# A change to a kernel

A Trainium2 kernel in Tile. Each change is traced through the code before it is run; then its result is given, and at the end why.

## The inputs

From the reference program:

~~~python
kernel_name = 'mk_adaln_d1_jaxref_r8_e7a46e'
~~~

The reference program's inputs, by name, type and shape:

~~~text
L0_attn_x: float32 [4, 512, 256]
L0_attn_wq: float32 [2048, 256]
L0_attn_wk: float32 [2048, 256]
L0_attn_wv: float32 [2048, 256]
L0_attn_wo: float32 [256, 2048]
L0_attn_q_norm_w: float32 [128]
L0_attn_k_norm_w: float32 [128]
L0_attn_rope_cos: float32 [256, 64]
L0_attn_rope_sin: float32 [256, 64]
L0_ffn_gate_weight: float32 [64, 256]
L0_ffn_Wg: float32 [64, 176, 256]
L0_ffn_Wu: float32 [64, 176, 256]
L0_ffn_Wd: float32 [64, 256, 176]
L0_ffn_Sg: float32 [352, 256]
L0_ffn_Su: float32 [352, 256]
L0_ffn_Sd: float32 [256, 352]
L0_c: float32 [4, 256]
L0_wmod: float32 [256, 1536]
~~~

## The kernel

This version passes the check below.

~~~python
from contextlib import ExitStack
import concourse.bass as bass
import concourse.tile as tile
from concourse import mybir
from concourse._compat import with_exitstack
from concourse.masks import make_identity, make_upper_triangular
F32 = mybir.dt.float32
I32 = mybir.dt.int32
U32 = mybir.dt.uint32
AF = mybir.ActivationFunctionType
ALU = mybir.AluOpType
AX = mybir.AxisListType
PSUM = bass.MemoryType.PSUM
DRAM = bass.MemoryType.DRAM
P = 128
B, T, D = 4, 512, 256
NT = B * T
KC = D // P
NI = T // P
H, HD = 16, 128
HG = 4
NG = H // HG
SOFTCAP = 50.0
EPS_RMS = 1e-6
EPS_LN = 1e-5
E, M, CAP, TOPK = 64, 176, 96, 6
EG, TOPG = 8, 3
EPG = E // EG
MC, MP = 2, 88
MS = 352
MS_CHUNKS = [(0, 128), (128, 128), (256, 96)]
GA, SB, CB, GB = 0, 1, 2, 3
MANUAL = {mybir.EngineType.PE, mybir.EngineType.Activation, mybir.EngineType.DVE, mybir.EngineType.Pool}
@with_exitstack
def adaln_attention_moe(ctx: ExitStack, tc: tile.TileContext, x, wq, wk, wv, wo, qkw, rope,
                        gate, wgu, wd, sgu, sd, c, wmod, out):
    nc = tc.nc
    const = ctx.enter_context(tc.tile_pool(name="const", bufs=1))
    psum = ctx.enter_context(tc.tile_pool(name="psum", bufs=2, space=PSUM))
    dram = ctx.enter_context(tc.tile_pool(name="dram", bufs=1, space=DRAM))
    def bank(tag):
        return psum.tile([P, 512], F32, tag=tag, name=f"ps_{tag}")
    h2_d = dram.tile([NT, D], F32, name="h2_d")
    y_d = dram.tile([E * CAP, D], F32, name="y_d")
    mod_d = dram.tile([1, B * 4 * D], F32, name="mod_d")
    ident = const.tile([P, P], F32, name="ident")
    make_identity(nc, ident)
    ones = const.tile([P, P], F32, name="ones")
    nc.gpsimd.memset(ones, 1.0)
    tri = const.tile([P, P], F32, name="tri")
    make_upper_triangular(nc, tri, val=1.0, diag=False)
    mhalf = const.tile([P, 2 * HG], F32, name="mhalf")
    nc.gpsimd.memset(mhalf, -0.5)
    before = const.tile([P, EG, EG], F32, name="before")
    nc.gpsimd.memset(before, 1.0)
    nc.gpsimd.affine_select(out=before, in_=before, pattern=[[1, EG], [-1, EG]], compare_op=ALU.is_gt,
                            fill=0.0, base=0, channel_multiplier=0)
    def iota(shape, start, step, name):
        t = const.tile(shape, F32, name=name)
        nc.gpsimd.iota(t, pattern=[[step, shape[1]]], base=start, channel_multiplier=0,
                       allow_small_or_imprecise_dtypes=True)
        return t
    expert_id = iota([P, E], 0, 1, "expert_id")
    expert_base = iota([P, E], 0, CAP, "expert_base")
    from_end = iota([E, T], NT, -1, "from_end")
    from_start = iota([E, T], 1, 1, "from_start")
    x_sb = const.tile([P, B * NI, D], F32, name="x_sb")
    hT = const.tile([P, KC, NT], F32, name="hT")
    mods = const.tile([P, B, 4, D], F32, name="mods")
    saT = const.tile([P, KC, B], F32, name="saT")
    caT = const.tile([P, KC, B], F32, name="caT")
    g_qk = const.tile([P, H], F32, name="g_qk")
    gate_sb = const.tile([P, KC, E], F32, name="gate_sb")
    cum = const.tile([P, B * NI + 1, E], F32, name="cum")
    key = const.tile([E, NT], F32, name="key")
    lasts = const.tile([E, B], F32, name="lasts")
    w_tok = const.tile([P, B * NI, 8], F32, name="w_tok")
    slot_tok = const.tile([P, B * NI, TOPK], I32, name="slot_tok")
    def load_x(b, eng=nc.sync):
        eng.dma_start(out=x_sb[:, b * NI:(b + 1) * NI, :], in_=x[b].rearrange("(i p) d -> p i d", p=P))
    load_x(0)
    nc.gpsimd.memset(cum[:, 0, :], 0.0)
    def rsqrt(pool, src, scale, eps, n, name):
        v = pool.tile([P, n], F32, tag=f"{name}v", name=f"{name}v")
        r = pool.tile([P, n], F32, tag=f"{name}r", name=f"{name}r")
        nc.gpsimd.tensor_scalar(v, src, scale, eps, ALU.mult, ALU.add)
        nc.gpsimd.tensor_tensor(r, v, mhalf[:, :n], ALU.pow)
        return r
    def statistics(pool, b):
        st = pool.tile([P, NI, 6], F32, tag="st", name="st")
        mv = pool.tile([P, NI, 2], F32, tag="mv", name="mv")
        for i in range(NI):
            nc.vector.bn_stats(st[:, i, :], x_sb[:, b * NI + i, :])
            nc.vector.bn_aggr(mv[:, i, :], st[:, i, :])
        return mv, rsqrt(pool, mv[:, :, 1], 1.0, EPS_LN, NI, "ln")
    def normalized(pool, b, mv, r):
        xn = pool.tile([P, NI, D], F32, tag="xn", name="xn")
        for i in range(NI):
            nc.vector.tensor_scalar(xn[:, i, :], x_sb[:, b * NI + i, :], mv[:, i, 0:1], r[:, i:i + 1],
                                    ALU.subtract, ALU.mult)
        return xn
    def transposed(src, k):
        ps = bank("tr")
        for i in range(NI):
            nc.tensor.transpose(ps[:, i * P:(i + 1) * P], src[:, i, k * P:(k + 1) * P], ident)
        return ps
    with ExitStack() as att:
        att.enter_context(tc.manual_schedule(engines=MANUAL))
        wp = att.enter_context(tc.tile_pool(name="w_att", bufs=2))
        ln = att.enter_context(tc.tile_pool(name="ln", bufs=1))
        tokp = att.enter_context(tc.tile_pool(name="tok", bufs=2))
        qkp = att.enter_context(tc.tile_pool(name="qk", bufs=2))
        vp = att.enter_context(tc.tile_pool(name="v", bufs=1))
        esp = att.enter_context(tc.tile_pool(name="es", bufs=2))
        smp = att.enter_context(tc.tile_pool(name="small", bufs=4))
        steps = [(b, g) for b in range(B) for g in range(NG)]
        NS = len(steps)
        NU = NS * HG
        weights = {}
        def load_weights(n, names):
            for name in names:
                src = {"q": wq, "k": wk, "v": wv, "o": wo}[name]
                t = wp.tile(list(src.shape[1:]), F32, tag=f"w{name}", name=f"w{name}")
                nc.sync.dma_start(out=t, in_=src[steps[n][1]])
                weights[n, name] = t
        v_tiles = []
        for n in range(2):
            t = vp.tile([P, NI, HG, HD + 1], F32, name=f"v_{n}")
            nc.gpsimd.memset(t[:, :, :, HD:HD + 1], 1.0)
            v_tiles.append(t)
        def attention_input(b):
            xn = normalized(ln, b, *statistics(ln, b))
            yield
            for k in range(KC):
                nc.vector.tensor_scalar(hT[:, k, b * T:(b + 1) * T], transposed(xn, k),
                                        caT[:, k, b:b + 1], saT[:, k, b:b + 1], ALU.mult, ALU.add)
            yield
        qkT = {}
        held = {}
        def product(u, name):
            n, i = divmod(u, HG)
            lo = steps[n][0] * T + i * P
            ps = bank("mm")
            for k in range(KC):
                nc.tensor.matmul(ps, hT[:, k, lo:lo + P], weights[n, name][:, k, :], start=(k == 0), stop=(k == KC - 1))
            return ps
        def project_qk(u):
            ss = smp.tile([P, 2 * HG], F32, tag="ss", name="ss")
            both = []
            for j, name in enumerate("qk"):
                ps = product(u, name)
                t = tokp.tile([P, HG * HD], F32, tag=f"tok{name}", name=f"tok{name}")
                sq = smp.tile([P, HG * HD], F32, tag="sq", name="sq", bufs=2)
                nc.scalar.copy(t, ps)
                nc.scalar.activation(sq, t, AF.Square)
                nc.vector.tensor_reduce(ss[:, j * HG:(j + 1) * HG], sq.rearrange("p (h d) -> p h d", d=HD), AX.X, ALU.add)
                both.append(t)
            held[u] = both, rsqrt(smp, ss, 1.0 / HD, EPS_RMS, 2 * HG, "rms")
        def scale_qk(u):
            both, r = held[u]
            for j, t in enumerate(both):
                tv = t.rearrange("p (h d) -> p h d", d=HD)
                nc.vector.tensor_mul(tv, tv, r[:, j * HG:(j + 1) * HG].unsqueeze(2).to_broadcast([P, HG, HD]))
        def project_v(u):
            n, i = divmod(u, HG)
            nc.vector.tensor_copy(v_tiles[n % 2][:, i, :, 0:HD], product(u, "v").rearrange("p (h d) -> p h d", d=HD))
        def transpose_qk(u):
            n, i = divmod(u, HG)
            g = steps[n][1]
            if i == 0:
                qkT[n] = [qkp.tile([P, HG, T], F32, tag=f"{name}T", name=f"{name}T") for name in "qk"]
            both, _ = held.pop(u)
            for j, t in enumerate(both):
                ps = bank("tr")
                for h in range(HG):
                    nc.tensor.transpose(ps[:, h * P:(h + 1) * P], t[:, h * HD:(h + 1) * HD], ident)
                pv = ps.rearrange("p (h t) -> p h t", t=P)
                dst = qkT[n][j][:, :, i * P:(i + 1) * P]
                if j == 0:
                    nc.scalar.copy(dst, pv)
                else:
                    gb = g_qk[:, g * HG:(g + 1) * HG].unsqueeze(2).to_broadcast([P, HG, P])
                    nc.vector.tensor_mul(dst, pv, gb)
        base = {0: 0, 1: 512, 3: 896, 2: 1024}
        es_of, at_of, attnT = {}, {}, {}
        def scores(u):
            n, h = divmod(u, HG)
            qT, kT = (t[:, h, :] for t in qkT[n])
            es = es_of[u] = esp.tile([P, 3 * 512], F32, tag="es", name="es")
            for js in ((0,), (1, 3), (2,)):
                ps = bank("sc")
                at = 0
                for j in js:
                    nc.tensor.matmul(ps[:, at:at + T - j * P], kT[:, j * P:(j + 1) * P], qT[:, j * P:],
                                     start=True, stop=True)
                    at += T - j * P
                nc.scalar.activation(es[:, base[js[0]]:base[js[0]] + at], ps[:, :at], AF.Tanh,
                                     scale=HD ** -0.5 / SOFTCAP)
            nc.scalar.activation(es[:, :1280], es[:, :1280], AF.Exp, scale=SOFTCAP)
            dg = es.rearrange("p (a q) -> p a q", q=512)[:, :, 0:P]
            nc.gpsimd.affine_select(out=dg, in_=dg, pattern=[[0, 3], [1, P]], compare_op=ALU.is_ge, fill=0.0,
                                    base=0, channel_multiplier=-1)
            d3 = es[:, base[3]:base[3] + P]
            nc.gpsimd.affine_select(out=d3, in_=d3, pattern=[[1, P]], compare_op=ALU.is_ge, fill=0.0,
                                    base=0, channel_multiplier=-1)
        def attend(u):
            n, h = divmod(u, HG)
            es = es_of.pop(u)
            at = at_of[u] = avp.tile([P, NI, HD], F32, tag="attn", name="attn")
            for half in range(2):
                ps = bank("av")
                pv = ps[:, :2 * (HD + 1)].rearrange("p (i d) -> p i d", d=HD + 1)
                for i2 in range(2):
                    i = 2 * half + i2
                    for j in range(i + 1):
                        lo = base[j] + (i - j) * P
                        nc.tensor.matmul(pv[:, i2, :], es[:, lo:lo + P], v_tiles[n % 2][:, j, h, :],
                                         start=(j == 0), stop=(j == i))
                rd = smp.tile([P, 2, 1], F32, tag="rd", name="rd")
                nc.vector.reciprocal(rd, pv[:, :, HD:HD + 1])
                nc.vector.tensor_mul(at[:, 2 * half:2 * half + 2, :], pv[:, :, 0:HD], rd.to_broadcast([P, 2, HD]))
        def transpose_attn(u):
            n, h = divmod(u, HG)
            if h == 0:
                attnT[n] = avp.tile([P, HG, T], F32, tag="attnT", name="attnT", bufs=1)
            at = at_of.pop(u)
            ps = bank("tr")
            for i in range(NI):
                nc.tensor.transpose(ps[:, i * P:(i + 1) * P], at[:, i, :], ident)
            nc.vector.tensor_copy(attnT[n][:, h, :], ps)
        def project_out(n):
            b = steps[n][0]
            for i in range(NI):
                ps = bank("mm")
                for h in range(HG):
                    nc.tensor.matmul(ps[:, :D], attnT[n][:, h, i * P:(i + 1) * P], weights[n, "o"][:, h, :],
                                     start=(h == 0), stop=(h == HG - 1))
                t = smp.tile([P, D], F32, tag="yo", name="yo", bufs=2)
                nc.vector.tensor_mul(t, ps[:, :D], mods[:, b, GA, :])
                nc.vector.tensor_add(x_sb[:, b * NI + i, :], x_sb[:, b * NI + i, :], t)
        def route(b):
            mv, r = statistics(ln, b)
            yield
            xn = normalized(ln, b, mv, r)
            yield
            nc.vector.tensor_mul(xn, xn, mods[:, b, CB:CB + 1, :].to_broadcast([P, NI, D]))
            nc.vector.tensor_add(xn, xn, mods[:, b, SB:SB + 1, :].to_broadcast([P, NI, D]))
            nc.sync.dma_start(out=h2_d[b * T:(b + 1) * T, :].rearrange("(i p) d -> p i d", p=P), in_=xn)
            yield
            for k in range(KC):
                nc.scalar.copy(hT[:, k, b * T:(b + 1) * T], transposed(xn, k))
            yield
            ps = bank("mm")
            lg = ps[:, :NI * E].rearrange("p (i e) -> p i e", e=E)
            for i in range(NI):
                for k in range(KC):
                    nc.tensor.matmul(lg[:, i, :], hT[:, k, b * T + i * P:b * T + (i + 1) * P], gate_sb[:, k, :],
                                     start=(k == 0), stop=(k == KC - 1))
            s = rt.tile([P, NI, E], F32, name="s")
            t1 = rt.tile([P, NI], F32, name="t1")
            nc.vector.tensor_reduce(t1, lg, AX.X, ALU.max)
            nc.vector.tensor_sub(s, lg, t1.unsqueeze(2).to_broadcast([P, NI, E]))
            nc.scalar.activation(s, s, AF.Exp)
            yield
            nc.vector.tensor_reduce(t1, s, AX.X, ALU.add)
            nc.vector.reciprocal(t1, t1)
            nc.vector.tensor_mul(s, s, t1.unsqueeze(2).to_broadcast([P, NI, E]))
            gs = rt.tile([P, NI, EG], F32, name="gs")
            nc.vector.tensor_reduce(gs, s.rearrange("p i (g e) -> p i g e", e=EPG), AX.X, ALU.max)
            yield
            gt = rt.tile([P, NI, EG, EG], F32, name="gt")
            eq = rt.tile([P, NI, EG, EG], F32, name="eq")
            other = gs.unsqueeze(2).to_broadcast([P, NI, EG, EG])
            own = gs.unsqueeze(3).to_broadcast([P, NI, EG, EG])
            nc.vector.tensor_tensor(gt, other, own, ALU.is_gt)
            nc.vector.tensor_tensor(eq, other, own, ALU.is_equal)
            nc.vector.tensor_mul(eq, eq, before.unsqueeze(1).to_broadcast([P, NI, EG, EG]))
            nc.vector.tensor_add(gt, gt, eq)
            gm = rt.tile([P, NI * EG], F32, name="gm")
            nc.vector.tensor_reduce(gm, gt.rearrange("p i g k -> p (i g) k"), AX.X, ALU.add)
            nc.vector.tensor_scalar(gm, gm, TOPG - 0.5, None, ALU.is_lt)
            sg = s.rearrange("p i (g e) -> p (i g) e", e=EPG)
            nc.vector.tensor_mul(sg, sg, gm.unsqueeze(2).to_broadcast([P, NI * EG, EPG]))
            yield
            ix = rt.tile([P, NI, 8], U32, name="ix")
            for i in range(NI):
                nc.vector.max(w_tok[:, b * NI + i, :], s[:, i, :])
                nc.vector.max_index(ix[:, i, :], w_tok[:, b * NI + i, :], s[:, i, :])
            ixf = rt.tile([P, NI, 8], F32, name="ixf")
            nc.vector.tensor_copy(ixf, ix)
            yield
            one_hot = rt.tile([P, NI, TOPK, E], F32, name="one_hot")
            for i in range(NI):
                nc.vector.tensor_tensor(one_hot[:, i], expert_id.unsqueeze(1).to_broadcast([P, TOPK, E]),
                                        ixf[:, i, 0:TOPK].unsqueeze(2).to_broadcast([P, TOPK, E]), ALU.is_equal)
            yield
            mask = rt.tile([P, NI, E], F32, name="mask")
            nc.vector.tensor_reduce(mask, one_hot.rearrange("p i k e -> p i e k"), AX.X, ALU.add)
            yield
            for i in range(NI):
                nc.vector.tensor_add(cum[:, b * NI + i + 1, :], cum[:, b * NI + i, :], mask[:, i, :])
            yield
            pp = bank("mm")
            nc.tensor.matmul(pp[:, :NI * E], tri, mask.rearrange("p i e -> p (i e)"), start=True, stop=False)
            nc.tensor.matmul(pp[:, :NI * E], ones, cum[:, b * NI:(b + 1) * NI, :].rearrange("p i e -> p (i e)"),
                             start=False, stop=True)
            slot = rt.tile([P, NI, E], F32, name="slot")
            nc.vector.tensor_scalar(slot.rearrange("p i e -> p (i e)"), pp[:, :NI * E], float(CAP - 1), None, ALU.min)
            nc.vector.tensor_add(slot, slot, expert_base.unsqueeze(1).to_broadcast([P, NI, E]))
            yield
            nc.vector.tensor_mul(one_hot, one_hot, slot.unsqueeze(2).to_broadcast([P, NI, TOPK, E]))
            sf = rt.tile([P, NI, TOPK], F32, name="sf")
            nc.vector.tensor_reduce(sf, one_hot, AX.X, ALU.add)
            nc.vector.tensor_copy(slot_tok[:, b * NI:(b + 1) * NI, :], sf)
            yield
            mt = bank("tr")
            for i in range(NI):
                nc.tensor.transpose(mt[:E, i * P:(i + 1) * P], mask[:, i, :], ident)
            nc.vector.scalar_tensor_tensor(key[:, b * T:(b + 1) * T], from_end, float(-b * T), mt[:E, :],
                                           ALU.add, ALU.mult)
            tl = rt.tile([E, T], F32, name="tl")
            nc.vector.scalar_tensor_tensor(tl, from_start, float(b * T), mt[:E, :], ALU.add, ALU.mult)
            nc.vector.tensor_reduce(lasts[:, b:b + 1], tl, AX.X, ALU.max)
            yield
        queue = []
        def pieces(u):
            b, at = divmod(u - NG * HG - 1, NG * HG)
            if at == 0 and 0 <= b < B - 1:
                queue.append(route(b))
            b, at = divmod(u + 10, NG * HG)
            if at == 0 and 0 < b < B:
                queue.insert(0, attention_input(b))
            while queue and next(queue[0], queue) is queue:
                queue.pop(0)
        mod = ExitStack()
        mp = mod.enter_context(tc.tile_pool(name="mod", bufs=1))
        c_sb = mp.tile([P, KC, B], F32, name="c_sb")
        nc.scalar.dma_start(out=c_sb, in_=c)
        wm = mp.tile([P, KC, 6 * D], F32, name="wm")
        nc.scalar.dma_start(out=wm[:, :, :2 * D], in_=wmod[:, :, :2 * D])
        load_weights(0, "qkvo")
        load_weights(1, "o")
        qkw_sb = mp.tile([P, 2], F32, name="qkw_sb")
        nc.scalar.dma_start(out=qkw_sb, in_=qkw)
        rope_sb = mp.tile([P, 2, H], F32, name="rope_sb")
        nc.scalar.dma_start(out=rope_sb, in_=rope)
        nc.scalar.dma_start(out=wm[:, :, 2 * D:], in_=wmod[:, :, 2 * D:])
        nc.scalar.dma_start(out=gate_sb, in_=gate)
        for b in range(1, B):
            load_x(b, nc.scalar)
        sil = mp.tile([P, KC, B], F32, name="sil")
        nc.scalar.activation(sil, c_sb, AF.Exp, scale=-1.0)
        nc.vector.tensor_scalar(sil, sil, 1.0, None, ALU.add)
        nc.vector.reciprocal(sil, sil)
        nc.vector.tensor_mul(sil, sil, c_sb)
        first = attention_input(0)
        next(first)
        ps = bank("mm")
        for j in range(4):
            for k in range(KC):
                nc.tensor.matmul(ps[:, j * B:(j + 1) * B], wm[:, k, j * P:(j + 1) * P], sil[:, k, :],
                                 start=(k == 0), stop=(k == KC - 1))
        psv = ps[:, :4 * B].rearrange("p (j b) -> p j b", b=B)
        nc.vector.tensor_copy(saT, psv[:, 0:2, :])
        nc.vector.tensor_scalar(caT, psv[:, 2:4, :], 1.0, None, ALU.add)
        next(first)
        rsq = mp.tile([P, 2, H], F32, name="rope_sq")
        nc.vector.tensor_mul(rsq, rope_sb, rope_sb)
        nc.vector.tensor_add(g_qk, rsq[:, 0, :], rsq[:, 1, :])
        nc.vector.tensor_scalar(g_qk, g_qk, qkw_sb[:, 0:1], qkw_sb[:, 1:2], ALU.mult, ALU.mult)
        def modulation():
            rows = mp.tile([B, 4, D], F32, name="rows")
            for n in range(2):
                ps = bank("av")
                for k in range(KC):
                    nc.tensor.matmul(ps[:B, :], sil[:, k, :], wm[:, k, (1 + n) * 512:(2 + n) * 512],
                                     start=(k == 0), stop=(k == KC - 1))
                nc.vector.tensor_copy(rows[:, 2 * n:2 * n + 2, :], ps[:B, :].rearrange("p (j d) -> p j d", d=D))
            nc.vector.tensor_scalar(rows[:, CB, :], rows[:, CB, :], 1.0, None, ALU.add)
            a = mp.tile([B, D], F32, name="gabs")
            s = mp.tile([B, D], F32, name="gsign")
            for j in (GA, GB):
                g = rows[:, j, :]
                nc.vector.scalar_tensor_tensor(a, g, -1.0, g, ALU.mult, ALU.max)
                nc.vector.tensor_scalar(a, a, 0.25, None, ALU.max)
                nc.vector.tensor_scalar(s, g, 0.0, 2.0, ALU.is_ge, ALU.mult)
                nc.vector.scalar_tensor_tensor(g, s, -1.0, a, ALU.add, ALU.mult)
            nc.scalar.dma_start(out=mod_d.rearrange("a (b n) -> (a b) n", b=B), in_=rows.rearrange("b j d -> b (j d)"))
            nc.scalar.dma_start(out=mods.rearrange("p b j d -> p (b j d)"), in_=mod_d.to_broadcast([P, B * 4 * D]))
        modulation()
        mod.close()
        rt = att.enter_context(tc.tile_pool(name="route", bufs=1))
        avp = att.enter_context(tc.tile_pool(name="av", bufs=2))
        for u in range(-HG, NU + 2):
            p, s, a, t = u + HG, u, u - 1, u - 2
            if 0 <= p < NU:
                n, i = divmod(p, HG)
                if i == 0 and n + 1 < NS:
                    load_weights(n + 1, "qkv")
                project_qk(p)
                if u < 0:
                    project_v(p)
            if 0 <= t < NU:
                transpose_attn(t)
            if -HG < u <= 0:
                scale_qk(p - 1)
                transpose_qk(p - 1)
            if 0 <= s < NU:
                scores(s)
            if u >= 0 and p < NU:
                scale_qk(p)
            if 0 <= a < NU:
                attend(a)
            if u >= 0 and p < NU:
                project_v(p)
            if t >= 0 and t % HG == HG - 1:
                project_out(t // HG)
                if t // HG + 2 < NS:
                    load_weights(t // HG + 2, "o")
            if u >= 0 and p < NU:
                transpose_qk(p)
            pieces(u)
        while queue:
            pieces(NU + 2)
        for _ in route(B - 1):
            pass
    wexp = ctx.enter_context(tc.tile_pool(name="w_exp", bufs=5))
    ffn = ctx.enter_context(tc.tile_pool(name="ffn", bufs=1))
    work = ctx.enter_context(tc.tile_pool(name="work", bufs=3))
    sgu_sb = ffn.tile([P, KC, 2, MS], F32, name="sgu_sb")
    nc.sync.dma_start(out=sgu_sb, in_=sgu)
    sd_sb = ffn.tile([P, len(MS_CHUNKS), D], F32, name="sd_sb")
    for ci, (lo, m) in enumerate(MS_CHUNKS):
        nc.sync.dma_start(out=sd_sb[:m, ci, :], in_=sd[lo:lo + m, :])
    def load_experts(e2):
        a = wexp.tile([P, 2, KC, 2, M], F32, tag="wgu", name="wgu")
        nc.sync.dma_start(out=a, in_=wgu[2 * e2:2 * e2 + 2].rearrange("e p k g m -> p e k g m"))
        d = wexp.tile([MP, 2, MC, D], F32, tag="wd", name="wd")
        nc.sync.dma_start(out=d, in_=wd[2 * e2:2 * e2 + 2].rearrange("e p c d -> p e c d"))
        return a, d
    ysh = ffn.tile([P, B * NI, D], F32, name="ysh")
    key2 = ffn.tile([E, NT], F32, name="key2")
    top = ffn.tile([E, CAP], F32, name="top")
    def top_round(r):
        src, dst = (key, key2) if r % 2 == 0 else (key2, key)
        nc.vector.max(top[:, 8 * r:8 * r + 8], src)
        if 8 * (r + 1) < CAP:
            nc.vector.match_replace(dst, top[:, 8 * r:8 * r + 8], src, 0.0)
    def shared(b):
        hs = work.tile([P, len(MS_CHUNKS), T], F32, tag="hs", name="hs", bufs=2)
        for ci, (lo, m) in enumerate(MS_CHUNKS):
            pg, pu = bank("mm"), bank("sc")
            for gi, ps in enumerate((pg, pu)):
                for k in range(KC):
                    nc.tensor.matmul(ps[:m, :], sgu_sb[:, k, gi, lo:lo + m], hT[:, k, b * T:(b + 1) * T],
                                     start=(k == 0), stop=(k == KC - 1))
            sg = work.tile([P, T], F32, tag="sg", name="sg")
            nc.scalar.activation(sg[:m, :], pg[:m, :], AF.Silu)
            nc.vector.tensor_mul(hs[:m, ci, :], sg[:m, :], pu[:m, :])
        for i in range(NI):
            ps = bank("av")
            for ci, (lo, m) in enumerate(MS_CHUNKS):
                nc.tensor.matmul(ps[:, :D], hs[:m, ci, i * P:(i + 1) * P], sd_sb[:m, ci, :],
                                 start=(ci == 0), stop=(ci == len(MS_CHUNKS) - 1))
            nc.scalar.copy(ysh[:, b * NI + i, :], ps[:, :D])
    for r in range(CAP // 8):
        top_round(r)
        if r % 3 == 1:
            shared(r // 3)
    tab = ffn.tile([E, CAP], F32, name="tab")
    last = ffn.tile([E, 1], F32, name="last")
    nc.vector.tensor_scalar(tab, top, -1.0, float(NT), ALU.mult, ALU.add)
    nc.vector.tensor_scalar(tab, tab, float(NT - 1), None, ALU.min)
    nc.vector.tensor_reduce(last, lasts, AX.X, ALU.max)
    nc.vector.tensor_scalar(tab[:, CAP - 1:CAP], last, -1.0, 0.0, ALU.add, ALU.max)
    ps = bank("tr")
    nc.tensor.transpose(ps[:CAP, :E], tab, ident[:E, :E])
    tab_i = ffn.tile([CAP, E], I32, name="tab_i")
    nc.vector.tensor_copy(tab_i, ps[:CAP, :E])
    for e in range(E):
        if e % 2 == 0:
            a, d = load_experts(e // 2)
        xe = work.tile([CAP, D], F32, tag="xe", name="xe", bufs=6)
        nc.gpsimd.indirect_dma_start(out=xe, out_offset=None, in_=h2_d,
                                     in_offset=bass.IndirectOffsetOnAxis(ap=tab_i[:, e:e + 1], axis=0))
        ps = bank("tr")
        for k in range(KC):
            nc.tensor.transpose(ps[:, k * CAP:(k + 1) * CAP], xe[:, k * P:(k + 1) * P], ident[:CAP, :CAP])
        xT = work.tile([P, KC, CAP], F32, tag="xT", name="xT")
        nc.vector.tensor_copy(xT.rearrange("p k c -> p (k c)"), ps[:, :KC * CAP])
        gu = bank("mm")
        guv = gu[:MP, :2 * MC * CAP].rearrange("p (g m c) -> p g m c", g=2, m=MC)
        for gi in range(2):
            for m in range(MC):
                for k in range(KC):
                    nc.tensor.matmul(guv[:, gi, m, :], a[:, e % 2, k, gi, m * MP:(m + 1) * MP], xT[:, k, :],
                                     start=(k == 0), stop=(k == KC - 1))
        act = work.tile([MP, MC, CAP], F32, tag="act", name="act")
        nc.scalar.activation(act, guv[:, 0], AF.Silu)
        nc.vector.tensor_mul(act, act, guv[:, 1])
        po = bank("av")
        for m in range(MC):
            nc.tensor.matmul(po[:CAP, :D], act[:, m, :], d[:, e % 2, m, :], start=(m == 0), stop=(m == MC - 1))
        oe = work.tile([CAP, D], F32, tag="oe", name="oe")
        nc.scalar.copy(oe, po[:CAP, :D])
        nc.scalar.dma_start(out=y_d[e * CAP:(e + 1) * CAP, :], in_=oe)
    for t in range(B * NI):
        for k in range(TOPK):
            gk = work.tile([P, D], F32, tag="gk", name="gk", bufs=8)
            nc.gpsimd.indirect_dma_start(out=gk, out_offset=None, in_=y_d,
                                         in_offset=bass.IndirectOffsetOnAxis(ap=slot_tok[:, t, k:k + 1], axis=0))
            nc.vector.scalar_tensor_tensor(ysh[:, t, :], gk, w_tok[:, t, k:k + 1], ysh[:, t, :], ALU.mult, ALU.add)
        o = work.tile([P, D], F32, tag="o", name="o")
        nc.vector.tensor_mul(o, ysh[:, t, :], mods[:, t // NI, GB, :])
        nc.vector.tensor_add(o, o, x_sb[:, t, :])
        b, i = divmod(t, NI)
        nc.sync.dma_start(out=out[b, i * P:(i + 1) * P, :], in_=o)
def kernel(L0_attn_x, L0_attn_wq, L0_attn_wk, L0_attn_wv, L0_attn_wo, L0_attn_q_norm_w, L0_attn_k_norm_w,
           L0_attn_rope_cos, L0_attn_rope_sin, L0_ffn_gate_weight, L0_ffn_Wg, L0_ffn_Wu, L0_ffn_Wd, L0_ffn_Sg,
           L0_ffn_Su, L0_ffn_Sd, L0_c, L0_wmod):
    import numpy as np
    import concourse.bacc as bacc
    from concourse.bass_utils import run_bass_kernel_spmd
    def features_first(a):
        a = np.asarray(a)
        return a.reshape(a.shape[0], KC, P).transpose(2, 1, 0)
    def by_group(w):
        return np.asarray(w).reshape(NG, HG * HD, KC, P).transpose(0, 3, 2, 1)
    def for_pairs(table):
        return np.repeat(np.asarray(table)[:H], 2, axis=1).T
    Wg, Wu, Wd = (np.asarray(a) for a in (L0_ffn_Wg, L0_ffn_Wu, L0_ffn_Wd))
    wmod = np.asarray(L0_wmod)
    ins = {
        "x": np.asarray(L0_attn_x),
        "wq": by_group(L0_attn_wq),
        "wk": by_group(L0_attn_wk),
        "wv": by_group(L0_attn_wv),
        "wo": np.asarray(L0_attn_wo).reshape(D, NG, HG, HD).transpose(1, 3, 2, 0),
        "qkw": np.stack([np.asarray(L0_attn_q_norm_w), np.asarray(L0_attn_k_norm_w)], axis=1),
        "rope": np.stack([for_pairs(L0_attn_rope_cos), for_pairs(L0_attn_rope_sin)], axis=1),
        "gate": features_first(L0_ffn_gate_weight),
        "wgu": np.stack([Wg, Wu], axis=1).reshape(E, 2, M, KC, P).transpose(0, 4, 3, 1, 2),
        "wd": Wd.reshape(E, D, MC, MP).transpose(0, 3, 2, 1),
        "sgu": np.stack([features_first(L0_ffn_Sg), features_first(L0_ffn_Su)], axis=2),
        "sd": np.asarray(L0_ffn_Sd).T,
        "c": features_first(L0_c),
        "wmod": wmod.reshape(KC, P, 6 * D).transpose(1, 0, 2),
    }
    nc = bacc.Bacc("TRN2", target_bir_lowering=False, num_devices=1)
    arrays, args = {}, []
    for name, a in ins.items():
        a = np.ascontiguousarray(a)
        arrays[f"in_{name}"] = a
        args.append(nc.dram_tensor(f"in_{name}", a.shape, mybir.dt.from_np(a.dtype), kind="ExternalInput").ap())
    args.append(nc.dram_tensor("out_0", (B, T, D), F32, kind="ExternalOutput").ap())
    with tile.TileContext(nc) as tc:
        adaln_attention_moe(tc, *args)
    r = run_bass_kernel_spmd(nc, [arrays], core_ids=[0])
    return r.results[0]["out_0"]
~~~

## The check

Each version is built for the chip and then run in the instruction-level simulator with its race detector on. The run must end, and the outputs must be finite and agree with the reference within bounds. A version can fail by a data race, a semaphore race, a deadlock, NaN or inf, wrong values, a read of memory that it has not written, or a refusal by the build. The simulator fills memory that was never written with NaN and refuses most reads of bytes that still belong to an earlier tile. Tile gives a tile its slot at its first write; tiles of one tag take their slots in the order in which the code first writes them, while other ready work may be reordered; a deadlock over slots is found when the kernel is built. The race detector takes semaphore waits and drains, with what follows from them, as order. Queue order serves between TensorE's matmuls and transposes, except in the row-tile case below; on another engine it does not order a compute instruction's write after an earlier compute instruction's read, whatever the distance. It also counts as data races, when nothing orders them, two engines on one PSUM bank and 32-partition quadrant, reads included; two matmuls from different row tiles of one tiling mode into one bank and quadrant; and two Pool instructions in which different Q7 cores both read or both write the same 16 partitions, the cores being counted from each operand's start partition. A wait on an engine's compute instruction covers its earlier compute instructions. Most reads of SBUF or PSUM bytes last written under another tensor's name are refused, padding included.

## Change 1, to the kernel above

~~~diff
--- before.py
+++ after.py
@@ -30,6 +30,10 @@
 MS = 352
 MS_CHUNKS = [(0, 128), (128, 128), (256, 96)]
 GA, SB, CB, GB = 0, 1, 2, 3
+ROW, W0, ID0, TOK = 272, D, D + TOPK, D + 2 * TOPK
+SPARE = E * CAP
+NY = NT + P
+XB = 4
 MANUAL = {mybir.EngineType.PE, mybir.EngineType.Activation, mybir.EngineType.DVE, mybir.EngineType.Pool}
 @with_exitstack
 def adaln_attention_moe(ctx: ExitStack, tc: tile.TileContext, x, wq, wk, wv, wo, qkw, rope,
@@ -40,8 +44,8 @@
     dram = ctx.enter_context(tc.tile_pool(name="dram", bufs=1, space=DRAM))
     def bank(tag):
         return psum.tile([P, 512], F32, tag=tag, name=f"ps_{tag}")
-    h2_d = dram.tile([NT, D], F32, name="h2_d")
-    y_d = dram.tile([E * CAP, D], F32, name="y_d")
+    slots_d = dram.tile([SPARE + TOPK * NT, ROW], F32, name="slots_d")
+    y_d = [dram.tile([NY, D], F32, name=f"y{j}_d") for j in range(2)]
     mod_d = dram.tile([1, B * 4 * D], F32, name="mod_d")
     ident = const.tile([P, P], F32, name="ident")
     make_identity(nc, ident)
@@ -61,9 +65,20 @@
                        allow_small_or_imprecise_dtypes=True)
         return t
     expert_id = iota([P, E], 0, 1, "expert_id")
-    expert_base = iota([P, E], 0, CAP, "expert_base")
-    from_end = iota([E, T], NT, -1, "from_end")
-    from_start = iota([E, T], 1, 1, "from_start")
+    expert_base = iota([P, E], 1, CAP, "expert_base")
+    spare = const.tile([P, NI, TOPK], F32, name="spare")
+    nc.gpsimd.iota(spare, pattern=[[P, NI], [NT, TOPK]], base=SPARE + 1, channel_multiplier=1,
+                   allow_small_or_imprecise_dtypes=True)
+    number = const.tile([P, B * NI], I32, name="number")
+    nc.gpsimd.iota(number, pattern=[[P, B * NI]], base=0, channel_multiplier=1)
+    low = const.tile([CAP, XB], F32, name="low")
+    nc.gpsimd.memset(low, 0.0)
+    nc.gpsimd.affine_select(out=low, in_=low, pattern=[[0, XB]], compare_op=ALU.is_gt, fill=1.0,
+                            base=CAP - 1, channel_multiplier=-1)
+    low_i = const.tile([CAP, XB], I32, name="low_i")
+    nc.vector.tensor_scalar(low_i, low, float(NT + CAP - 1), None, ALU.mult)
+    blank = const.tile([P, ROW], F32, name="blank")
+    nc.gpsimd.memset(blank, 0.0)
     x_sb = const.tile([P, B * NI, D], F32, name="x_sb")
     hT = const.tile([P, KC, NT], F32, name="hT")
     mods = const.tile([P, B, 4, D], F32, name="mods")
@@ -72,10 +87,7 @@
     g_qk = const.tile([P, H], F32, name="g_qk")
     gate_sb = const.tile([P, KC, E], F32, name="gate_sb")
     cum = const.tile([P, B * NI + 1, E], F32, name="cum")
-    key = const.tile([E, NT], F32, name="key")
-    lasts = const.tile([E, B], F32, name="lasts")
-    w_tok = const.tile([P, B * NI, 8], F32, name="w_tok")
-    slot_tok = const.tile([P, B * NI, TOPK], I32, name="slot_tok")
+    shareT = const.tile([E, NT], F32, name="shareT")
     def load_x(b, eng=nc.sync):
         eng.dma_start(out=x_sb[:, b * NI:(b + 1) * NI, :], in_=x[b].rearrange("(i p) d -> p i d", p=P))
     load_x(0)
@@ -93,12 +105,10 @@
             nc.vector.bn_stats(st[:, i, :], x_sb[:, b * NI + i, :])
             nc.vector.bn_aggr(mv[:, i, :], st[:, i, :])
         return mv, rsqrt(pool, mv[:, :, 1], 1.0, EPS_LN, NI, "ln")
-    def normalized(pool, b, mv, r):
-        xn = pool.tile([P, NI, D], F32, tag="xn", name="xn")
+    def normalized(xn, b, mv, r):
         for i in range(NI):
             nc.vector.tensor_scalar(xn[:, i, :], x_sb[:, b * NI + i, :], mv[:, i, 0:1], r[:, i:i + 1],
                                     ALU.subtract, ALU.mult)
-        return xn
     def transposed(src, k):
         ps = bank("tr")
         for i in range(NI):
@@ -129,7 +139,8 @@
             nc.gpsimd.memset(t[:, :, :, HD:HD + 1], 1.0)
             v_tiles.append(t)
         def attention_input(b):
-            xn = normalized(ln, b, *statistics(ln, b))
+            xn = ln.tile([P, NI, D], F32, tag="xn", name="xn")
+            normalized(xn, b, *statistics(ln, b))
             yield
             for k in range(KC):
                 nc.vector.tensor_scalar(hT[:, k, b * T:(b + 1) * T], transposed(xn, k),
@@ -238,14 +249,19 @@
                 t = smp.tile([P, D], F32, tag="yo", name="yo", bufs=2)
                 nc.vector.tensor_mul(t, ps[:, :D], mods[:, b, GA, :])
                 nc.vector.tensor_add(x_sb[:, b * NI + i, :], x_sb[:, b * NI + i, :], t)
+        def scatter(b, rows, to):
+            d = nc.gpsimd.indirect_dma_start(out=slots_d, out_offset=bass.IndirectOffsetOnAxis(ap=to, axis=0),
+                                             in_=rows, in_offset=None)
+            return d
         def route(b):
             mv, r = statistics(ln, b)
             yield
-            xn = normalized(ln, b, mv, r)
+            row = rt.tile([P, NI, ROW], F32, name="row")
+            xn = row[:, :, 0:D]
+            normalized(xn, b, mv, r)
             yield
             nc.vector.tensor_mul(xn, xn, mods[:, b, CB:CB + 1, :].to_broadcast([P, NI, D]))
             nc.vector.tensor_add(xn, xn, mods[:, b, SB:SB + 1, :].to_broadcast([P, NI, D]))
-            nc.sync.dma_start(out=h2_d[b * T:(b + 1) * T, :].rearrange("(i p) d -> p i d", p=P), in_=xn)
             yield
             for k in range(KC):
                 nc.scalar.copy(hT[:, k, b * T:(b + 1) * T], transposed(xn, k))
@@ -283,16 +299,20 @@
             nc.vector.tensor_mul(sg, sg, gm.unsqueeze(2).to_broadcast([P, NI * EG, EPG]))
             yield
             ix = rt.tile([P, NI, 8], U32, name="ix")
-            for i in range(NI):
-                nc.vector.max(w_tok[:, b * NI + i, :], s[:, i, :])
-                nc.vector.max_index(ix[:, i, :], w_tok[:, b * NI + i, :], s[:, i, :])
-            ixf = rt.tile([P, NI, 8], F32, name="ixf")
-            nc.vector.tensor_copy(ixf, ix)
+            w8 = rt.tile([P, NI, 8], F32, name="w8")
+            for i in range(NI):
+                nc.vector.max(w8[:, i, :], s[:, i, :])
+                nc.vector.max_index(ix[:, i, :], w8[:, i, :], s[:, i, :])
+            ids = row[:, :, ID0:ID0 + TOPK]
+            nc.vector.tensor_copy(ids, ix[:, :, 0:TOPK])
+            nc.gpsimd.memset(row[:, :, TOK + 1:], 0.0)
+            nc.gpsimd.tensor_copy(row[:, :, W0:W0 + TOPK], w8[:, :, 0:TOPK])
+            nc.gpsimd.tensor_copy(row.bitcast(I32)[:, :, TOK:TOK + 1], number[:, b * NI:(b + 1) * NI].unsqueeze(2))
             yield
             one_hot = rt.tile([P, NI, TOPK, E], F32, name="one_hot")
             for i in range(NI):
                 nc.vector.tensor_tensor(one_hot[:, i], expert_id.unsqueeze(1).to_broadcast([P, TOPK, E]),
-                                        ixf[:, i, 0:TOPK].unsqueeze(2).to_broadcast([P, TOPK, E]), ALU.is_equal)
+                                        ids[:, i, :].unsqueeze(2).to_broadcast([P, TOPK, E]), ALU.is_equal)
             yield
             mask = rt.tile([P, NI, E], F32, name="mask")
             nc.vector.tensor_reduce(mask, one_hot.rearrange("p i k e -> p i e k"), AX.X, ALU.add)
@@ -304,23 +324,39 @@
             nc.tensor.matmul(pp[:, :NI * E], tri, mask.rearrange("p i e -> p (i e)"), start=True, stop=False)
             nc.tensor.matmul(pp[:, :NI * E], ones, cum[:, b * NI:(b + 1) * NI, :].rearrange("p i e -> p (i e)"),
                              start=False, stop=True)
+            nc.tensor.matmul(pp[:, NI * E:(NI + 1) * E], ones, cum[:, (b + 1) * NI, :], start=True, stop=True)
+            place = rt.tile([P, NI, E], F32, name="place")
+            nc.vector.tensor_copy(place.rearrange("p i e -> p (i e)"), pp[:, :NI * E])
+            fits = rt.tile([P, NI, E], F32, name="fits")
+            nc.vector.scalar_tensor_tensor(fits, pp[:, NI * E:(NI + 1) * E].unsqueeze(1).to_broadcast([P, NI, E]), -1.0,
+                                           place, ALU.add, ALU.is_equal)
+            nc.vector.scalar_tensor_tensor(fits, place, float(CAP - 1), fits, ALU.is_lt, ALU.max)
             slot = rt.tile([P, NI, E], F32, name="slot")
-            nc.vector.tensor_scalar(slot.rearrange("p i e -> p (i e)"), pp[:, :NI * E], float(CAP - 1), None, ALU.min)
-            nc.vector.tensor_add(slot, slot, expert_base.unsqueeze(1).to_broadcast([P, NI, E]))
+            nc.vector.scalar_tensor_tensor(slot, place, float(CAP - 1), expert_base.unsqueeze(1).to_broadcast([P, NI, E]),
+                                           ALU.min, ALU.add)
+            nc.vector.tensor_mul(slot, slot, fits)
             yield
             nc.vector.tensor_mul(one_hot, one_hot, slot.unsqueeze(2).to_broadcast([P, NI, TOPK, E]))
+            yield
             sf = rt.tile([P, NI, TOPK], F32, name="sf")
             nc.vector.tensor_reduce(sf, one_hot, AX.X, ALU.add)
-            nc.vector.tensor_copy(slot_tok[:, b * NI:(b + 1) * NI, :], sf)
-            yield
-            mt = bank("tr")
-            for i in range(NI):
-                nc.tensor.transpose(mt[:E, i * P:(i + 1) * P], mask[:, i, :], ident)
-            nc.vector.scalar_tensor_tensor(key[:, b * T:(b + 1) * T], from_end, float(-b * T), mt[:E, :],
-                                           ALU.add, ALU.mult)
-            tl = rt.tile([E, T], F32, name="tl")
-            nc.vector.scalar_tensor_tensor(tl, from_start, float(b * T), mt[:E, :], ALU.add, ALU.mult)
-            nc.vector.tensor_reduce(lasts[:, b:b + 1], tl, AX.X, ALU.max)
+            sp = rt.tile([P, NI, TOPK], F32, name="sp")
+            nc.vector.scalar_tensor_tensor(sp, sf, 0.0, spare, ALU.is_equal, ALU.mult)
+            to = rt.tile([P, NI, TOPK], I32, name="to", bufs=2)
+            nc.vector.scalar_tensor_tensor(to, sf, -1.0, sp, ALU.add, ALU.add)
+            yield
+            share = rt.tile([P, NI, E], F32, name="share")
+            nc.vector.scalar_tensor_tensor(share, place, CAP - 1.5, s, ALU.is_gt, ALU.mult)
+            nc.vector.tensor_mul(share, share, mask)
+            for i in range(NI):
+                for k in range(TOPK):
+                    scatter(b, row[:, i, :], to[:, i, k:k + 1])
+                    if k % 2 == 1:
+                        yield
+            ps = bank("tr")
+            for i in range(NI):
+                nc.tensor.transpose(ps[:E, i * P:(i + 1) * P], share[:, i, :], ident)
+            nc.vector.tensor_copy(shareT[:, b * T:(b + 1) * T], ps[:E, :])
             yield
         queue = []
         def pieces(u):
@@ -330,6 +366,8 @@
             b, at = divmod(u + 10, NG * HG)
             if at == 0 and 0 < b < B:
                 queue.insert(0, attention_input(b))
+            advance()
+        def advance():
             while queue and next(queue[0], queue) is queue:
                 queue.pop(0)
         mod = ExitStack()
@@ -385,8 +423,15 @@
                 nc.vector.tensor_scalar(a, a, 0.25, None, ALU.max)
                 nc.vector.tensor_scalar(s, g, 0.0, 2.0, ALU.is_ge, ALU.mult)
                 nc.vector.scalar_tensor_tensor(g, s, -1.0, a, ALU.add, ALU.mult)
-            nc.scalar.dma_start(out=mod_d.rearrange("a (b n) -> (a b) n", b=B), in_=rows.rearrange("b j d -> b (j d)"))
-            nc.scalar.dma_start(out=mods.rearrange("p b j d -> p (b j d)"), in_=mod_d.to_broadcast([P, B * 4 * D]))
+            nc.sync.dma_start(out=mod_d.rearrange("a (b n) -> (a b) n", b=B), in_=rows.rearrange("b j d -> b (j d)"))
+            nc.sync.dma_start(out=mods.rearrange("p b j d -> p (b j d)"), in_=mod_d.to_broadcast([P, B * 4 * D]))
+        def clear():
+            nc.gpsimd.iota(blank.bitcast(I32)[:, TOK:TOK + 1], pattern=[[0, 1]], base=NT, channel_multiplier=1)
+            nc.sync.dma_start(out=slots_d[:SPARE, :].rearrange("(e c) r -> c e r", c=CAP),
+                              in_=blank[:CAP, :].unsqueeze(1).to_broadcast([CAP, E, ROW]))
+            for y in y_d:
+                nc.sync.dma_start(out=y.rearrange("(j p) d -> p j d", p=P),
+                                  in_=blank[:, :D].unsqueeze(1).to_broadcast([P, NY // P, D]))
         modulation()
         mod.close()
         rt = att.enter_context(tc.tile_pool(name="route", bufs=1))
@@ -409,6 +454,7 @@
                 scores(s)
             if u >= 0 and p < NU:
                 scale_qk(p)
+            advance()
             if 0 <= a < NU:
                 attend(a)
             if u >= 0 and p < NU:
@@ -420,11 +466,14 @@
             if u >= 0 and p < NU:
                 transpose_qk(p)
             pieces(u)
+            if u == 2:
+                clear()
         while queue:
-            pieces(NU + 2)
+            advance()
         for _ in route(B - 1):
             pass
-    wexp = ctx.enter_context(tc.tile_pool(name="w_exp", bufs=5))
+    ctx.enter_context(tc.manual_schedule(engines=MANUAL))
+    wexp = ctx.enter_context(tc.tile_pool(name="w_exp", bufs=7))
     ffn = ctx.enter_context(tc.tile_pool(name="ffn", bufs=1))
     work = ctx.enter_context(tc.tile_pool(name="work", bufs=3))
     sgu_sb = ffn.tile([P, KC, 2, MS], F32, name="sgu_sb")
@@ -432,20 +481,29 @@
     sd_sb = ffn.tile([P, len(MS_CHUNKS), D], F32, name="sd_sb")
     for ci, (lo, m) in enumerate(MS_CHUNKS):
         nc.sync.dma_start(out=sd_sb[:m, ci, :], in_=sd[lo:lo + m, :])
-    def load_experts(e2):
+    pairs, groups = {}, {}
+    def load_pair(j):
         a = wexp.tile([P, 2, KC, 2, M], F32, tag="wgu", name="wgu")
-        nc.sync.dma_start(out=a, in_=wgu[2 * e2:2 * e2 + 2].rearrange("e p k g m -> p e k g m"))
+        nc.sync.dma_start(out=a, in_=wgu[2 * j:2 * j + 2].rearrange("e p k g m -> p e k g m"))
         d = wexp.tile([MP, 2, MC, D], F32, tag="wd", name="wd")
-        nc.sync.dma_start(out=d, in_=wd[2 * e2:2 * e2 + 2].rearrange("e p c d -> p e c d"))
-        return a, d
-    ysh = ffn.tile([P, B * NI, D], F32, name="ysh")
-    key2 = ffn.tile([E, NT], F32, name="key2")
-    top = ffn.tile([E, CAP], F32, name="top")
-    def top_round(r):
-        src, dst = (key, key2) if r % 2 == 0 else (key2, key)
-        nc.vector.max(top[:, 8 * r:8 * r + 8], src)
-        if 8 * (r + 1) < CAP:
-            nc.vector.match_replace(dst, top[:, 8 * r:8 * r + 8], src, 0.0)
+        nc.sync.dma_start(out=d, in_=wd[2 * j:2 * j + 2].rearrange("e p c d -> p e c d"))
+        pairs[j] = a, d
+    def load_group(j):
+        xe = work.tile([CAP, XB, ROW], F32, tag="xe", name="xe")
+        nc.sync.dma_start(out=xe, in_=slots_d[j * XB * CAP:(j + 1) * XB * CAP, :].rearrange("(e c) r -> c e r", c=CAP))
+        groups[j] = [xe]
+    def weights_of(j):
+        xe, = groups[j]
+        w = work.tile([CAP, XB, TOPK], F32, tag="w", name="w")
+        ids = expert_id[:CAP, j * XB:(j + 1) * XB].unsqueeze(2).to_broadcast([CAP, XB, TOPK])
+        nc.vector.tensor_tensor(w, xe[:, :, ID0:ID0 + TOPK], ids, ALU.is_equal)
+        nc.vector.tensor_mul(w, w, xe[:, :, W0:W0 + TOPK])
+        w1 = work.tile([CAP, XB], F32, tag="w1", name="w1")
+        nc.vector.tensor_reduce(w1, w, AX.X, ALU.add)
+        nc.vector.tensor_tensor(w1, w1, low, ALU.max)
+        to = work.tile([CAP, XB], I32, tag="to", name="to")
+        nc.vector.tensor_tensor(to, xe.bitcast(I32)[:, :, TOK], low_i, ALU.max)
+        groups[j] += [w1, to]
     def shared(b):
         hs = work.tile([P, len(MS_CHUNKS), T], F32, tag="hs", name="hs", bufs=2)
         for ci, (lo, m) in enumerate(MS_CHUNKS):
@@ -454,40 +512,30 @@
                 for k in range(KC):
                     nc.tensor.matmul(ps[:m, :], sgu_sb[:, k, gi, lo:lo + m], hT[:, k, b * T:(b + 1) * T],
                                      start=(k == 0), stop=(k == KC - 1))
-            sg = work.tile([P, T], F32, tag="sg", name="sg")
+            sg = work.tile([P, T], F32, tag="sg", name="sg", bufs=2)
             nc.scalar.activation(sg[:m, :], pg[:m, :], AF.Silu)
             nc.vector.tensor_mul(hs[:m, ci, :], sg[:m, :], pu[:m, :])
+        ysh = work.tile([P, NI, D], F32, tag="ysh", name="ysh", bufs=2)
         for i in range(NI):
             ps = bank("av")
             for ci, (lo, m) in enumerate(MS_CHUNKS):
                 nc.tensor.matmul(ps[:, :D], hs[:m, ci, i * P:(i + 1) * P], sd_sb[:m, ci, :],
                                  start=(ci == 0), stop=(ci == len(MS_CHUNKS) - 1))
-            nc.scalar.copy(ysh[:, b * NI + i, :], ps[:, :D])
-    for r in range(CAP // 8):
-        top_round(r)
-        if r % 3 == 1:
-            shared(r // 3)
-    tab = ffn.tile([E, CAP], F32, name="tab")
-    last = ffn.tile([E, 1], F32, name="last")
-    nc.vector.tensor_scalar(tab, top, -1.0, float(NT), ALU.mult, ALU.add)
-    nc.vector.tensor_scalar(tab, tab, float(NT - 1), None, ALU.min)
-    nc.vector.tensor_reduce(last, lasts, AX.X, ALU.max)
-    nc.vector.tensor_scalar(tab[:, CAP - 1:CAP], last, -1.0, 0.0, ALU.add, ALU.max)
-    ps = bank("tr")
-    nc.tensor.transpose(ps[:CAP, :E], tab, ident[:E, :E])
-    tab_i = ffn.tile([CAP, E], I32, name="tab_i")
-    nc.vector.tensor_copy(tab_i, ps[:CAP, :E])
-    for e in range(E):
-        if e % 2 == 0:
-            a, d = load_experts(e // 2)
-        xe = work.tile([CAP, D], F32, tag="xe", name="xe", bufs=6)
-        nc.gpsimd.indirect_dma_start(out=xe, out_offset=None, in_=h2_d,
-                                     in_offset=bass.IndirectOffsetOnAxis(ap=tab_i[:, e:e + 1], axis=0))
+            nc.scalar.copy(ysh[:, i, :], ps[:, :D])
+        nc.sync.dma_start(out=y_d[0][b * T:(b + 1) * T, :].rearrange("(i p) d -> p i d", p=P), in_=ysh)
+    for b in range(B):
+        shared(b)
+    o95 = ffn.tile([E, D], F32, name="o95")
+    xTs, acts = {}, {}
+    def features(e):
+        xe = groups[e // XB][0]
         ps = bank("tr")
         for k in range(KC):
-            nc.tensor.transpose(ps[:, k * CAP:(k + 1) * CAP], xe[:, k * P:(k + 1) * P], ident[:CAP, :CAP])
-        xT = work.tile([P, KC, CAP], F32, tag="xT", name="xT")
-        nc.vector.tensor_copy(xT.rearrange("p k c -> p (k c)"), ps[:, :KC * CAP])
+            nc.tensor.transpose(ps[:, k * CAP:(k + 1) * CAP], xe[:, e % XB, k * P:(k + 1) * P], ident[:CAP, :CAP])
+        xTs[e] = work.tile([P, KC, CAP], F32, tag="xT", name="xT")
+        nc.vector.tensor_copy(xTs[e].rearrange("p k c -> p (k c)"), ps[:, :KC * CAP])
+    def up(e):
+        a, xT = pairs[e // 2][0], xTs.pop(e)
         gu = bank("mm")
         guv = gu[:MP, :2 * MC * CAP].rearrange("p (g m c) -> p g m c", g=2, m=MC)
         for gi in range(2):
@@ -495,26 +543,56 @@
                 for k in range(KC):
                     nc.tensor.matmul(guv[:, gi, m, :], a[:, e % 2, k, gi, m * MP:(m + 1) * MP], xT[:, k, :],
                                      start=(k == 0), stop=(k == KC - 1))
-        act = work.tile([MP, MC, CAP], F32, tag="act", name="act")
+        act = acts[e] = work.tile([MP, MC, CAP], F32, tag="act", name="act")
         nc.scalar.activation(act, guv[:, 0], AF.Silu)
-        nc.vector.tensor_mul(act, act, guv[:, 1])
+        return guv
+    def down(e):
+        d, act = pairs[e // 2][1], acts.pop(e)
+        _, w1, to = groups[e // XB]
         po = bank("av")
         for m in range(MC):
             nc.tensor.matmul(po[:CAP, :D], act[:, m, :], d[:, e % 2, m, :], start=(m == 0), stop=(m == MC - 1))
-        oe = work.tile([CAP, D], F32, tag="oe", name="oe")
-        nc.scalar.copy(oe, po[:CAP, :D])
-        nc.scalar.dma_start(out=y_d[e * CAP:(e + 1) * CAP, :], in_=oe)
-    for t in range(B * NI):
-        for k in range(TOPK):
-            gk = work.tile([P, D], F32, tag="gk", name="gk", bufs=8)
-            nc.gpsimd.indirect_dma_start(out=gk, out_offset=None, in_=y_d,
-                                         in_offset=bass.IndirectOffsetOnAxis(ap=slot_tok[:, t, k:k + 1], axis=0))
-            nc.vector.scalar_tensor_tensor(ysh[:, t, :], gk, w_tok[:, t, k:k + 1], ysh[:, t, :], ALU.mult, ALU.add)
-        o = work.tile([P, D], F32, tag="o", name="o")
-        nc.vector.tensor_mul(o, ysh[:, t, :], mods[:, t // NI, GB, :])
-        nc.vector.tensor_add(o, o, x_sb[:, t, :])
-        b, i = divmod(t, NI)
-        nc.sync.dma_start(out=out[b, i * P:(i + 1) * P, :], in_=o)
+        oe = work.tile([CAP, D], F32, tag="oe", name="oe", bufs=4)
+        nc.scalar.activation(oe, po[:CAP, :D], AF.Copy, scale=w1[:, e % XB:e % XB + 1])
+        nc.gpsimd.indirect_dma_start(out=y_d[e % 2],
+                                     out_offset=bass.IndirectOffsetOnAxis(ap=to[:, e % XB:e % XB + 1], axis=0),
+                                     in_=oe, in_offset=None, compute_op=ALU.add)
+        nc.sync.dma_start(out=o95[e:e + 1, :], in_=oe[CAP - 1:CAP, :])
+    for j in range(7):
+        load_pair(j)
+    load_group(0)
+    load_group(1)
+    weights_of(0)
+    features(0)
+    for e in range(E + 1):
+        if e < E:
+            if e % XB == 0 and e // XB + 2 < E // XB:
+                load_group(e // XB + 2)
+            guv = up(e)
+            if e + 1 < E:
+                features(e + 1)
+            nc.vector.tensor_mul(acts[e], acts[e], guv[:, 1])
+            if e % XB == XB - 1 and e + 1 < E:
+                weights_of(e // XB + 1)
+        if e >= 1:
+            down(e - 1)
+            if e % 2 == 0 and e // 2 + 6 < E // 2:
+                load_pair(e // 2 + 6)
+    for b in range(B):
+        own = [work.tile([P, NI, D], F32, tag=f"own{j}", name=f"own{j}", bufs=2) for j in range(2)]
+        for t, y in zip(own, y_d):
+            nc.sync.dma_start(out=t, in_=y[b * T:(b + 1) * T, :].rearrange("(i p) d -> p i d", p=P))
+        nc.gpsimd.tensor_add(own[0], own[0], own[1])
+        for i in range(0, NI, 2):
+            ps = bank("mm")
+            for i2 in range(2):
+                lo = b * T + (i + i2) * P
+                nc.tensor.matmul(ps[:, i2 * D:(i2 + 1) * D], shareT[:, lo:lo + P], o95, start=True, stop=True)
+            o = own[0][:, i:i + 2, :]
+            nc.vector.tensor_add(o, o, ps.rearrange("p (i d) -> p i d", d=D))
+            nc.vector.tensor_mul(o, o, mods[:, b, GB:GB + 1, :].to_broadcast([P, 2, D]))
+            nc.vector.tensor_add(o, o, x_sb[:, b * NI + i:b * NI + i + 2, :])
+        nc.sync.dma_start(out=out[b].rearrange("(i p) d -> p i d", p=P), in_=own[0])
 def kernel(L0_attn_x, L0_attn_wq, L0_attn_wk, L0_attn_wv, L0_attn_wo, L0_attn_q_norm_w, L0_attn_k_norm_w,
            L0_attn_rope_cos, L0_attn_rope_sin, L0_ffn_gate_weight, L0_ffn_Wg, L0_ffn_Wu, L0_ffn_Wd, L0_ffn_Sg,
            L0_ffn_Su, L0_ffn_Sd, L0_c, L0_wmod):
~~~

### Trace

1. The diff, hunk by hunk.
- Constants: ROW=272, W0=256, ID0=262, TOK=268, SPARE=6144, NY=2176, XB=4.
- DRAM: `slots_d` [18432, 272]; two `y_d` [2176, 256].
- New const tiles `spare`, `number`, `low`, `low_i`, `blank`, `shareT`; `expert_base` starts at 1.
- `normalized` writes into a given tile; `route` builds `row` [128,4,272].
- `scatter`: indirect DMA into `slots_d`.
- `route`: third matmul into `pp`; `place`, `fits`, `slot`, `sp`, `to`, `share`; 24 scatters.
- `advance()` runs twice per trip; `clear()` at u==2; mod DMAs move to sync.
- FFN under `manual_schedule`; `w_exp` bufs=7; `load_group`, `weights_of`, `features`, `up`, `down`; accumulating scatter into `y_d`; `o95`; new epilogue.

2. Is `row` written fully before a scatter reads it? Columns 0:256 come from `normalized`, 256:262 from `w8`, 262:268 from `ids`, 268 from `number` through the I32 view, 269:272 from `memset(row[:, :, TOK + 1:], 0.0)`. All 272 are covered. `number` is 128·j+p, the token index. Small int32 patterns read as fp32 are subnormals, finite. `blank` is zeroed, then column 268 gets NT+p.

3. Does the third `start=True` matmul spoil `pp`? The first group fills columns 0:256 and ends with `stop=True`; the third writes 256:320. The Trainium skill, "PSUM — Partial Sum Buffer", states that such a matmul clears bits, not data, and that matmuls complete in program order. Nothing accumulates into 0:256 afterwards. Both readers of `pp` are DVE, and the `fits` instruction has one PSUM input. The same holds for the epilogue's two `start=True, stop=True` matmuls.

4. Are the scatter indices right? `place` is the count of earlier tokens for that expert; columns 256:320 hold the total through batch b. `fits` is 1 when place<95 or place==total−1. `slot` = min(place,95)+1+96e, so `to` = 96e+min(place,95). With `sf`==0, `to` = 6144+128i+2048k+p, at most 6144+384+10240+127=16895 < 18432. Within one DMA the indices are unique: places below 95 differ, and one token per batch takes row 95. Spare rows repeat from batch to batch, and row 95 is rewritten by a later batch, which leaves the last token overall, as `last` gave before. That needs write-after-write order between DMAs on `slots_d`. Every scatter names the whole tile as `out`, so the tile's access history links them, and `clear()`'s DMA, traced at u==2, comes before route(0) at u=17.

5. Do the values match the old combination? Rows 0..94 are scaled by the token's own weight and added at its token row. For row 95, `low`=1 forces `w1`=max(w,1)=1 since softmax weights do not exceed 1, and `low_i`=2143 sends it to a dump row. Blank rows c go to 2048+c with features 0 and weight 0. `share` is s·mask where place>94.5, so `shareT.T @ o95` gives each overflow token its weight times row 95's output, as the old `min(place, CAP-1)` gather did. Within a `down` DMA the 96 targets are distinct. The int32 max is exact below 2^24. `y_d[0]` rows 0:2048 are overwritten by `ysh` before any add; `y_d[1]` starts at zero. The arithmetic agrees.

6. Do the accumulating DMAs collide? The Trainium skill, "DMA: Bandwidth & Descriptors", warns that an accumulating DMA loses a write landing in between and must follow the earlier DMA's semaphore. `down(e)` and `down(e+2)` both name the whole `y_d[e % 2]` tile as output, which chains them; the epilogue loads read the same tile afterwards.

7. Does the doubled `advance()` interleave generators badly? Counting yields in `route`: 13 up to `slot`, then the `one_hot` multiply (14), `to` (15), 12 in the scatter loop (27), the last (28). At two steps per trip, route(0) starts at u=17. `attention_input(2)` is inserted at u=22 and uses two steps, finishing by u=23; hT of batch 2 is first read at p=32, u=28. Thirty steps end near u=32, ahead of route(1) at u=33. `project_out(3)` runs at t=15, u=17, before `pieces(17)`, so `x_sb` is final. `statistics` tags: route's `mv` and `r` are consumed at its second step (u=18), long before u=22. PSUM: `pp`, the `tr` banks and their readers lie within one step. `lg` is read before its yield. `rt` tiles have one slot each, and each route ends before the next writes.

8. FFN slots under program order.
- `wgu`/`wd`, 7 slots: pairs 0..6 preload. At e=2, after `down(1)` (the last reader of pair 0), `load_pair(7)` takes the freed slot. The last is e=50, pair 31; e=52 gives 32, refused by the test.
- `xe`, 3 slots: groups 0, 1, then 2 at e=0. At e=4 group 3 loads; group 0 was last read by `features(3)` at e=2. The last load is group 15 at e=52.
- `w1`/`to`: `weights_of(1)` runs at e=3, `down(3)` uses group 0 at e=4; two live of three.
- `guv` is read by the `tensor_mul` in the same trip; `features` uses tag `tr`.
- Sync-queue `o95` copies depend only on earlier `oe` writes, so no cycle forms.

9. FFN space per partition, in bytes. Const: ident, ones, tri 1536; small tiles about 2600 with `blank` 1088; `x_sb` 16384; `hT` 16384; `mods` 16384; `gate_sb` 512; `cum` 4352; `shareT` 8192; about 66,400. `wexp`: (5632+4096)·7=68,096. `ffn`: 5632+3072+1024=9,728. `work`: xe 13,056; hs 12,288; sg 4,096; ysh 8,192; xT 2,304; act 2,304; oe 4,096; own 16,384; w, w1, to about 500; 63,200. Total about 207,400 against roughly 212,992 usable, a margin near 5.5 KB.

10. Attention-phase space. Const lost `from_end`, `from_start`, `key`, `lasts`, `w_tok`, `slot_tok` (about 13,200) and gained about 9,500. `rt` gains `row` 4352, `place`, `fits`, `share` 3072 and about 400 of small tiles, and loses `tl` 2048 and `ixf` 128. Net growth is about 2 KB. Sum: const 66,400; w_att 32,768; ln 4,250; tok 8,192; qk 32,768; v 4,128; es 12,288; small about 6,700; rt about 19,000; av 12,288: about 198,800, which fits.

11. Pool neighbours. `memset(low)` then `affine_select(low)` share partitions from 0, so each core keeps its own 16. The three Pool writes into `row`, and `tensor_add(own[0], ...)`, all start at partition 0 and touch SBUF only. The Pool writes into `row` for batch b+1 follow the scatters of b through the slot release. `activation` with a [96,1] scale matches `po[:CAP]`. `o95` rows 0..63 are all written before the epilogue matmul.

12. Weighing. No step found a certain fault. The riskiest new access is the accumulating scatter into `y_d[e % 2]`, with the rewrites of `slots_d` next; both are closed by naming the whole DRAM tile as `out`. Residual risks are a builder refusal of the int32 DVE operands or of SBUF space, and a race report on indirect DMAs. The forecast is a pass.

Verdict before the run: it passes the check (chance of passing: 72 in 100).

### Result

The version passed the check. It also gave the right result on a Trainium2 chip.

## Why change 1 passed

A near version read memory that it had not written, or went out of bounds:

~~~text
RuntimeError: Attempt to read data for sbuf tensor row_2055 (id: 343) accessed memory that's potentially conflicting with
  - wm_144 (line 376, id: 30)
~~~

From that version to this one:

~~~diff
--- before.py
+++ after.py
@@ -306,4 +306,5 @@
             ids = row[:, :, ID0:ID0 + TOPK]
             nc.vector.tensor_copy(ids, ix[:, :, 0:TOPK])
+            nc.gpsimd.memset(row[:, :, TOK + 1:], 0.0)
             nc.gpsimd.tensor_copy(row[:, :, W0:W0 + TOPK], w8[:, :, 0:TOPK])
             nc.gpsimd.tensor_copy(row.bitcast(I32)[:, :, TOK:TOK + 1], number[:, b * NI:(b + 1) * NI].unsqueeze(2))
~~~

The scatter `scatter(b, row[:, i, :], to[:, i, k:k + 1])` reads all 272 columns of `row`, but the payload fills only 269 of them:
- 0:256 from `normalized`
- 256:262 from `w8`
- 262:268 from `ids`
- 268 from `number`

`nc.gpsimd.memset(row[:, :, TOK + 1:], 0.0)` writes the remaining three columns, 269:272, under the name `row` before the first scatter.

The deciding rule is the check's: most reads of bytes last written under another tensor's name are refused, padding included. The pool `rt` is opened right after `mod.close()`, so `row` can land on bytes that `wm` held. Without the memset, the near version's message shows exactly this: a read of `row_2055` conflicts with `wm_144`. The message does not name the instruction. It is likely the first scatter, since the scatters are the only readers of the full row width.

No later code uses those columns, as `features` reads 0:256 and `weights_of` reads 256:269. On a chip the stale values would likely have done no harm (not run).

The other risk was ordering the DMAs into `slots_d` and `y_d[e % 2]`. Each scatter names the whole tile as `out` (the plain DMAs of `clear` into `slots_d` and of `shared` into `y_d[0]` name slices), and the run reported no race.

The trace in hindsight. Step 2 decided it, covering all 272 columns and naming the memset.

False steps:
- Step 7, "13 up to `slot`" and "the last (28)": there are 12 yields up to `slot` and 27 in all. With `attention_input(2)` that is 29 steps, not "Thirty", ending at u=31.
- Step 7, "`rt` tiles have one slot each": `to` has `bufs=2`.
- Step 10, "v 4,128": two tiles of 4·4·129·4 = 8,256 bytes make 16,512. The total is about 211,200, not "198,800", roughly 1,600 under about 212,800.

Steps 4 and 6 rested on unprinted builder tracking of indirect DMAs. The run settles that doubt, SBUF space and the int32 operands.

To carry over. When a change packs fields into a padded row tile and a DMA moves the full row width, list the writer of every column, padding included, under that tile's name.
